# A change to a kernel

A Trainium2 kernel in Tile. Each change is traced through the code before it is run; then its result is given, and at the end why.

## The inputs

From the reference program:

~~~python
kernel_name = 'mk_adaln_ffn_d1_seqx_r4_6cd185'
~~~

The reference program's inputs, by name, type and shape:

~~~text
x: float32 [64, 64, 1024]
itok_B_0_15: int32 [64]
L0_cond_weights: float32 [16, 64, 64]
L0_ffn_qweight: int32 [1024, 768]
L0_ffn_weight_scale: float32 [1024, 1]
L0_ffn_weight_zero_point: float32 [1024, 1]
L0_ffn_bias: float32 [1024]
~~~

## The kernel

This version passes the check below.

~~~python
from contextlib import ExitStack
import concourse.bass as bass
import concourse.tile as tile
from concourse import mybir
from concourse.bass import ds, ts
from concourse._compat import with_exitstack
F32 = mybir.dt.float32
FPR = mybir.dt.float32r
F16 = mybir.dt.float16
BF = mybir.dt.bfloat16
I32 = mybir.dt.int32
I16 = mybir.dt.int16
AF = mybir.ActivationFunctionType
ALU = mybir.AluOpType
AX = mybir.AxisListType
QMID = 32.0
SUMS = 2.0**-13
LEAST = 2.0**-100
EXPONENT = 0x7F800000
@with_exitstack
def adaln_ffn(ctx: ExitStack, tc: tile.TileContext, x, cond, cw, qw, ws, wz, bias, out):
    nc = tc.nc
    B, C, T = x.shape
    _, NK, D = cw.shape
    N = qw.shape[1]
    P = 128
    NP = B // 2
    KT = T // P
    LO, HI = slice(0, C), slice(C, P)
    xf = x.rearrange("(i j) c t -> (j c) i t", j=2)
    of = out.rearrange("(i j) c t -> (j c) i t", j=2)
    NG = NP // 2
    PLAIN = 2
    const = ctx.enter_context(tc.tile_pool(name="const", bufs=1))
    xp = ctx.enter_context(tc.tile_pool(name="xp", bufs=5))
    ap = ctx.enter_context(tc.tile_pool(name="ap", bufs=2))
    hp = ctx.enter_context(tc.tile_pool(name="hp", bufs=2))
    sp = ctx.enter_context(tc.tile_pool(name="sp", bufs=4))
    qp = ctx.enter_context(tc.tile_pool(name="qp", bufs=2))
    ps_h = ctx.enter_context(tc.tile_pool(name="ps_h", bufs=1, space=bass.MemoryType.PSUM))
    ps_o = ctx.enter_context(tc.tile_pool(name="ps_o", bufs=2, space=bass.MemoryType.PSUM))
    ps_s = ctx.enter_context(tc.tile_pool(name="ps_s", bufs=2, space=bass.MemoryType.PSUM))
    order = ctx.enter_context(tc.manual_schedule())
    low = ctx.enter_context(nc.allow_low_precision("bounds of magnitudes alone"))
    xts = {}
    def new_x(g):
        xts[g] = xp.tile([P, 2, T], F32, name="xt")
    def load_x(g):
        new_x(g)
        nc.sync.dma_start(xts[g], xf[:, 2 * g : 2 * g + 2, :])
    cb = const.tile([P, B], I32, name="cb")
    nc.sync.dma_start(cb, cond.partition_broadcast(P))
    one = const.tile([P, 2], F32, name="one")
    nc.vector.memset(one, 0.0)
    nc.scalar.activation(one, one, AF.Copy, bias=1.0)
    wbd = const.tile([P, 2 * PLAIN, P], F32, name="wbd")
    nc.gpsimd.memset(wbd, 0.0)
    qrs = {}
    def load_q(kt):
        qrs[kt] = qp.tile([P, N], I32, name="qr", bufs=KT)
        nc.sync.dma_start(qrs[kt], qw[ts(kt, P), :])
    def load_pair(p):
        g, i = divmod(p, 2)
        if i == 0:
            new_x(g)
        nc.sync.dma_start(xts[g][:, i, :], xf[:, p, :])
    def load_wbd(p, eng):
        for j, h in enumerate((LO, HI)):
            e = eng[j]
            k = e.value_load(cb[0:1, 2 * p + j : 2 * p + j + 1], min_val=0, max_val=NK - 1)
            e.dma_start(wbd[h, p, ts(j, D)], cw[:, ds(k, 1), :].rearrange("c o d -> c (o d)"))
    w32 = const.tile([P, NK, D], F32, name="w32")
    zsb = const.tile([P, N], F32, name="zsb")
    scb = const.tile([P, N], F32, name="scb")
    bib = const.tile([P, N], F32, name="bib")
    load_pair(0)
    load_q(0)
    load_wbd(0, (nc.sync, nc.scalar))
    load_pair(1)
    load_wbd(1, (nc.sync, nc.scalar))
    for kt in range(1, KT):
        load_q(kt)
    load_pair(2)
    load_wbd(2, (nc.sync, nc.sync))
    load_pair(3)
    load_wbd(3, (nc.sync, nc.sync))
    nc.sync.dma_start(scb, ws.rearrange("n o -> (n o)").partition_broadcast(P))
    nc.sync.dma_start(zsb, wz.rearrange("n o -> (n o)").partition_broadcast(P))
    for h in (LO, HI):
        nc.sync.dma_start(w32[h], cw)
    nc.sync.dma_start(bib, bias.partition_broadcast(P))
    load_x(2)
    load_x(3)
    ones = const.tile([P, P], BF, name="ones")
    nc.gpsimd.memset(ones, 0.0)
    for h in (LO, HI):
        nc.gpsimd.memset(ones[h, h], SUMS)
    field = const.tile([P, 1], I32, name="field")
    nc.gpsimd.iota(field, pattern=[[1, 1]], base=0, channel_multiplier=1)
    shift = const.tile([P, 1], I32, name="shift")
    nc.vector.tensor_scalar(field, field, 3, None, ALU.bitwise_and)
    nc.vector.tensor_scalar(shift, field, 1, 6, ALU.is_equal, ALU.mult)
    kio = const.tile([P, NK], I32, name="kio")
    nc.gpsimd.iota(kio, pattern=[[1, NK]], base=0, channel_multiplier=0)
    def powers(sums, up, down, pool):
        at_least = pool.tile([P, sums.shape[1]], F32, name="at_least")
        nc.vector.tensor_scalar(at_least, sums, LEAST, None, ALU.max)
        nc.vector.tensor_scalar(
            down.bitcast(I32), at_least.bitcast(I32), EXPONENT, EXPONENT, ALU.bitwise_and, ALU.bitwise_xor
        )
        nc.vector.tensor_scalar(up.bitcast(I32), at_least.bitcast(I32), EXPONENT, None, ALU.bitwise_and)
    qT = const.tile([P, KT, N], FPR, name="qT")
    qis = {}
    def unpack(kt):
        qis[kt] = qp.tile([P, N], I32, name="qi", bufs=3)
        nc.vector.tensor_scalar(qis[kt], qrs[kt], shift[:, 0:1], 63, ALU.arith_shift_right, ALU.bitwise_and)
    def centre(kt, eng):
        if eng is nc.scalar:
            nc.scalar.activation(qT[:, kt, :], qis[kt], AF.Copy, bias=-QMID)
        else:
            nc.vector.tensor_scalar(qT[:, kt, :], qis[kt], -QMID, None, ALU.add)
    tab = const.tile([P, NK, 2, D], F16, name="tab")
    wup_of = {}
    def weights_1():
        wl1 = const.tile([P, NK], BF, name="wl1")
        nc.vector.tensor_reduce(wl1, w32, AX.X, ALU.add, apply_absolute_value=True)
        wup_of[0] = wl1
    def weights_bounds():
        pw = ps_s.tile([P, NK], F32, name="pw", tag="s")
        nc.tensor.matmul(pw, lhsT=ones, rhs=wup_of[0], start=True, stop=True)
        wup_of[0] = pw
    def weights_2():
        wup = const.tile([P, NK], F32, name="wup")
        wdn = const.tile([P, NK], F32, name="wdn")
        powers(wup_of[0], wup, wdn, const)
        wsc = const.tile([P, NK, D], F32, name="wsc")
        nc.vector.tensor_tensor(wsc, w32, wdn.unsqueeze(2).to_broadcast([P, NK, D]), ALU.mult)
        nc.scalar.copy(tab[:, :, 0, :], wsc)
        wup_of[0], wup_of[1] = wup, wsc
    def weights_low():
        nc.vector.tensor_tensor(tab[:, :, 1, :], wup_of[1], tab[:, :, 0, :], ALU.subtract)
    cp = const.tile([P, NP], I32, name="cp")
    wupb = const.tile([P, NP], F32, name="wupb")
    hot = const.tile([P, NP, NK], F32, name="hot")
    def weights_4():
        cbv = cb.rearrange("p (i j) -> p i j", j=2)
        for j, h in enumerate((LO, HI)):
            nc.vector.tensor_copy(cp[h], cbv[h, :, j])
        nc.vector.tensor_tensor(
            hot, cp.unsqueeze(2).to_broadcast([P, NP, NK]), kio.unsqueeze(1).to_broadcast([P, NP, NK]), ALU.is_equal
        )
    def weights_3():
        nc.vector.tensor_tensor(hot, hot, wup_of[0].unsqueeze(1).to_broadcast([P, NP, NK]), ALU.mult)
        nc.vector.tensor_reduce(wupb, hot, AX.X, ALU.add)
    wsts = {}
    def select(g):
        for p in (2 * g, 2 * g + 1):
            wst = sp.tile([P, 2, 2, D], F16, name="wst")
            for j in range(2):
                k = nc.gpsimd.value_load(cb[0:1, 2 * p + j : 2 * p + j + 1], min_val=0, max_val=NK - 1)
                nc.gpsimd.tensor_copy(wst[:, :, j, :], tab[:, ds(k, 1), :, :].rearrange("p o a d -> p (o a) d"))
            wsts[p] = wst
    st = {g: {"u": one} for g in range(PLAIN)}
    def magnitudes(g, i):
        if i == 0:
            st[g] = {
                "l1": sp.tile([P, 2], BF, name="l1"),
                "xs": sp.tile([P, 2], F32, name="xs"),
                "hf": ap.tile([P, 2, T], F16, name="hf", bufs=1),
                "lf": ap.tile([P, 2, T], F16, name="lf"),
                "xa": ap.tile([P, 2, 2, T], F16, name="xa"),
            }
        junk = ap.tile([P, T], BF, name="junk", bufs=1)
        nc.scalar.activation(junk, xts[g][:, i, :], AF.Abs, accum_out=st[g]["l1"][:, i : i + 1])
    def bounds(g, sl=slice(0, 2)):
        pl = ps_s.tile([P, 2], F32, name="pl", tag="s")
        nc.tensor.matmul(pl[:, sl], lhsT=ones, rhs=st[g]["l1"][:, sl], start=True, stop=True)
        st[g]["pl"] = pl
    def scales(g, sl=slice(0, 2)):
        if "up" not in st[g]:
            st[g]["up"] = sp.tile([P, 2], F32, name="up")
            st[g]["down"] = sp.tile([P, 2], F32, name="down")
            st[g]["u"] = sp.tile([P, 2], F32, name="u")
        powers(st[g]["pl"][:, sl], st[g]["up"][:, sl], st[g]["down"][:, sl], sp)
    def unscales(g):
        nc.vector.scalar_tensor_tensor(
            st[g]["u"], st[g]["up"], 0.25, wupb[:, 2 * g : 2 * g + 2], ALU.mult, ALU.mult
        )
    def split(g, i):
        xt, down, hf, lf = xts[g][:, i, :], st[g]["down"][:, i : i + 1], st[g]["hf"][:, i, :], st[g]["lf"][:, i, :]
        nc.scalar.activation(hf, xt, AF.Copy, scale=down, accum_out=st[g]["xs"][:, i : i + 1])
        nc.vector.scalar_tensor_tensor(lf, xt, down, hf, ALU.mult, ALU.subtract)
    def stack_low(g, sl=slice(0, 2)):
        lf, xa = st[g]["lf"], st[g]["xa"]
        nc.sync.dma_start(xa[HI, sl, 0, :], lf[LO, sl, :])
        nc.sync.dma_start(xa[LO, sl, 1, :], lf[HI, sl, :])
    def stack_high(g, sl=slice(0, 2)):
        hf, xa = st[g]["hf"], st[g]["xa"]
        nc.scalar.copy(xa[LO, sl, 0, :], hf[LO, sl, :])
        nc.scalar.copy(xa[HI, sl, 1, :], hf[HI, sl, :])
    def split_sums(g):
        xs = st[g]["xs"]
        xh = sp.tile([P, 2, 2], F16, name="xh")
        for j, (h, o) in enumerate(((LO, HI), (HI, LO))):
            nc.scalar.copy(xh[h, :, j], xs[h, :])
            nc.vector.tensor_tensor(xh[o, :, j], xs[h, :], xh[h, :, j], ALU.subtract)
        st[g]["xh"] = xh
    hs_of = {}
    def feature_sums(g):
        xh = st[g]["xh"]
        pu = ps_s.tile([P, 2, 2], F32, name="pu", tag="s")
        for i in range(2):
            for a in range(2):
                nc.tensor.matmul(
                    pu[:, i, :],
                    lhsT=wsts[2 * g + i][:, a].rearrange("p j d -> p (j d)"),
                    rhs=xh[:, i, :],
                    start=(a == 0),
                    stop=(a == 1),
                )
        st[g]["pu"] = pu
    def unscale_sums(g):
        hs = sp.tile([P, 2], F32, name="hs")
        for j, h in enumerate((LO, HI)):
            nc.vector.tensor_tensor(hs[h, :], st[g]["pu"][h, :, j], st[g]["u"][h, :], ALU.mult)
        hs_of[g] = hs
    def plain_sums(g, i):
        if i == 0:
            st[g]["xs"] = sp.tile([P, 2], F32, name="xs")
        junk = ap.tile([P, T], BF, name="junk", bufs=1)
        nc.scalar.activation(junk, xts[g][:, i, :], AF.Copy, accum_out=st[g]["xs"][:, i : i + 1])
    def plain_feature_sums(g):
        pu = ps_s.tile([P, 2], F32, name="pu0", tag="s")
        for i in range(2):
            nc.tensor.matmul(
                pu[:, i : i + 1], lhsT=wbd[:, 2 * g + i, :], rhs=st[g]["xs"][:, i : i + 1], start=True, stop=True
            )
        st[g]["pu"] = pu
    def plain_unscale_sums(g):
        hs = sp.tile([P, 2], F32, name="hs")
        nc.vector.tensor_copy(hs, st[g]["pu"])
        hs_of[g] = hs
    hs_pair = {}
    def stage1_products(p):
        g, i = divmod(p, 2)
        pool, tag = (ps_o, "po") if p == 1 else (ps_h, "ph")
        ph = pool.tile([P, KT, 2, D], F32, name="ph", tag=tag)
        pf = ph.rearrange("p k j d -> p k (j d)")
        for kt in range(KT):
            if g < PLAIN:
                nc.tensor.matmul(pf[:, kt, :], lhsT=xts[g][:, i, ts(kt, P)], rhs=wbd[:, p, :], start=True, stop=True)
                continue
            for j in range(2):
                for a in range(2):
                    nc.tensor.matmul(
                        ph[:, kt, j, :],
                        lhsT=st[g]["xa"][:, i, j, ts(kt, P)],
                        rhs=wsts[p][:, a, j, :],
                        start=(a == 0),
                        stop=(a == 1),
                    )
        return pf
    def stage1_high(p, pf):
        hh = hp.tile([P, KT, P], FPR, name="hh")
        nc.scalar.copy(hh, pf)
        hs_pair[p] = [pf, hh]
    def stage1_low(p):
        pf, hh = hs_pair[p]
        hl = hp.tile([P, KT, P], FPR, name="hl")
        nc.vector.tensor_tensor(hl, pf, hh.bitcast(F32), ALU.subtract)
        hs_pair[p] = (hh, hl)
    def stage1(p):
        stage1_high(p, stage1_products(p))
        stage1_low(p)
    def add_bias(p):
        g, i = divmod(p, 2)
        xt = xts[g]
        nc.gpsimd.tensor_tensor(xt[:, i, :], xt[:, i, :], bib, ALU.add)
    def add_zero_point(p):
        g, i = divmod(p, 2)
        xt = xts[g]
        nc.vector.scalar_tensor_tensor(xt[:, i, :], zsb, hs_of[g][:, i : i + 1], xt[:, i, :], ALU.mult, ALU.add)
    pos = {}
    def stage2(p, nh, cols=None, po=None):
        if po is None and p not in pos:
            pos[p] = ps_o.tile([P, N], F32, name="po", tag="po")
        po = pos[p] if po is None else po
        cols = ts(nh, 512) if cols is None else cols
        at = cols if po.shape[1] == N else slice(0, po.shape[1])
        for kt in range(KT):
            for k in range(2):
                nc.tensor.matmul(
                    po[:, at],
                    lhsT=hs_pair[p][k][:, kt, :],
                    rhs=qT[:, kt, cols],
                    start=(kt == 0 and k == 0),
                    stop=(kt == KT - 1 and k == 1),
                )
    def stage2_tiles(p, kts):
        if p not in pos:
            pos[p] = ps_o.tile([P, N], F32, name="po", tag="po")
        for kt in kts:
            for k in range(2):
                for nh in range(2):
                    nc.tensor.matmul(
                        pos[p][:, ts(nh, 512)],
                        lhsT=hs_pair[p][k][:, kt, :],
                        rhs=qT[:, kt, ts(nh, 512)],
                        start=(kt == 0 and k == 0),
                        stop=(kt == KT - 1 and k == 1),
                    )
    def scale_out(p, cols=slice(0, N), po=None):
        g, i = divmod(p, 2)
        po = pos[p][:, cols] if po is None else po
        nc.vector.scalar_tensor_tensor(po, po, st[g]["u"][:, i : i + 1], scb[:, cols], ALU.mult, ALU.mult)
    def add_out(p, cols=slice(0, N), po=None):
        g, i = divmod(p, 2)
        xt = xts[g]
        po = pos[p][:, cols] if po is None else po
        nc.vector.tensor_tensor(xt[:, i, cols], po, xt[:, i, cols], ALU.add)
        nc.sync.dma_start(of[:, p, cols], xt[:, i, cols])
    def finish(p):
        scale_out(p)
        add_out(p)
    pc = ps_s.tile([P, P], F32, name="pc", tag="s")
    for _ in range(40):
        nc.tensor.matmul(pc, lhsT=ones, rhs=ones, start=True, stop=True)
    unpack(0)
    centre(0, nc.scalar)
    ph0 = stage1_products(0)
    ph1 = stage1_products(1)
    stage1_high(0, ph0)
    stage1_low(0)
    unpack(1)
    centre(1, nc.vector)
    stage1_high(1, ph1)
    stage1_low(1)
    stage2_tiles(0, range(0, 2))
    unpack(2)
    centre(2, nc.scalar)
    unpack(3)
    centre(3, nc.scalar)
    stage2_tiles(1, range(0, 2))
    stage2_tiles(0, range(2, 4))
    unpack(4)
    centre(4, nc.scalar)
    unpack(5)
    centre(5, nc.scalar)
    stage2_tiles(1, range(2, 4))
    stage2_tiles(0, range(4, 6))
    unpack(6)
    centre(6, nc.scalar)
    unpack(7)
    centre(7, nc.vector)
    stage2_tiles(0, range(6, 8))
    plain_sums(0, 0)
    plain_sums(0, 1)
    plain_feature_sums(0)
    plain_unscale_sums(0)
    ph2 = stage1_products(2)
    stage2_tiles(1, range(4, 8))
    weights_4()
    stage1_high(2, ph2)
    stage1_low(2)
    scale_out(0)
    nc.vector.tensor_scalar(zsb, zsb, -1.0, QMID, ALU.mult, ALU.add)
    nc.vector.tensor_tensor(zsb, zsb, scb, ALU.mult)
    add_zero_point(0)
    plain_sums(1, 0)
    plain_sums(1, 1)
    add_bias(0)
    add_bias(1)
    add_out(0)
    plain_feature_sums(1)
    ph3 = stage1_products(3)
    scale_out(1)
    stage1_high(3, ph3)
    add_zero_point(1)
    add_out(1)
    stage1_low(3)
    weights_1()
    weights_bounds()
    weights_2()
    weights_3()
    weights_low()
    magnitudes(2, 0)
    magnitudes(2, 1)
    select(2)
    bounds(2)
    stage2(2, 0)
    stage2(2, 1)
    scales(2)
    plain_unscale_sums(1)
    add_bias(2)
    add_bias(3)
    unscales(2)
    split(2, 0)
    split(2, 1)
    stack_low(2)
    add_zero_point(2)
    add_zero_point(3)
    load_x(4)
    stack_high(2)
    split_sums(2)
    magnitudes(3, 0)
    magnitudes(3, 1)
    add_bias(4)
    add_bias(5)
    select(3)
    stage2(3, 0)
    ph4 = stage1_products(4)
    feature_sums(2)
    bounds(3)
    stage2(3, 1)
    scale_out(2)
    stage1_high(4, ph4)
    add_out(2)
    stage1_low(4)
    scales(3)
    unscales(3)
    unscale_sums(2)
    split(3, 0)
    split(3, 1)
    stack_low(3)
    add_zero_point(4)
    def first_half(g):
        p = 2 * g
        ph = stage1_products(p + 1)
        scale_out(p - 1)
        stage1_high(p + 1, ph)
        add_out(p - 1)
        stage1_low(p + 1)
        if g + 3 < NG:
            load_x(g + 3)
        if g + 1 < NG:
            stack_high(g + 1)
            split_sums(g + 1)
        if g + 2 < NG:
            magnitudes(g + 2, 0)
            magnitudes(g + 2, 1)
        add_zero_point(p + 1)
        if g + 1 < NG:
            add_bias(p + 2)
            add_bias(p + 3)
        if g + 2 < NG:
            select(g + 2)
        stage2(p, 0)
        stage2(p, 1)
    def second_half(g):
        p = 2 * g + 1
        if g + 1 < NG:
            ph = stage1_products(p + 1)
            if g + 2 < NG:
                bounds(g + 2)
            feature_sums(g + 1)
        scale_out(p - 1)
        if g + 2 < NG:
            scales(g + 2)
            unscales(g + 2)
        if g + 1 < NG:
            unscale_sums(g + 1)
            stage1_high(p + 1, ph)
        add_out(p - 1)
        if g + 1 < NG:
            stage1_low(p + 1)
        if g + 2 < NG:
            split(g + 2, 0)
            split(g + 2, 1)
            stack_low(g + 2)
        if g + 1 < NG:
            add_zero_point(p + 1)
            stage2(p, 0)
            stage2(p, 1)
            return
        parts = ((slice(0, 512), ps_o, "po"), (slice(512, 768), ps_h, "ph"), (slice(768, N), ps_o, "po"))
        for cols, pool, tag in parts:
            po = pool.tile([P, cols.stop - cols.start], F32, name="pe", tag=tag)
            stage2(p, None, cols, po)
            scale_out(p, cols, po)
            add_out(p, cols, po)
    for g in range(2, NG):
        first_half(g)
        second_half(g)
_WORDS = [0, 0, 1, 2]
_LAYOUTS = {
    "x": lambda a: a,
    "itok_B_0_15": lambda a: a,
    "L0_cond_weights": lambda a: a.transpose(1, 0, 2),
    "L0_ffn_qweight": lambda a: a.reshape(len(a), -1, 3)[:, :, _WORDS].reshape(len(a), -1).T,
    "L0_ffn_weight_scale": lambda a: a,
    "L0_ffn_weight_zero_point": lambda a: a,
    "L0_ffn_bias": lambda a: a,
}
_OUTS = [((64, 64, 1024), "float32")]
def kernel(**inputs):
    import numpy as _np
    import concourse.bacc as _bacc
    import concourse.tile as _tile
    from concourse import mybir as _mybir
    from concourse.bass_utils import run_bass_kernel_spmd as _run
    nc = _bacc.Bacc("TRN2", target_bir_lowering=False, num_devices=1)
    arrays, args = {}, []
    for name, layout in _LAYOUTS.items():
        a = _np.ascontiguousarray(layout(_np.asarray(inputs[name])))
        arrays[f"in_{name}_dram"] = a
        args.append(nc.dram_tensor(f"in_{name}_dram", a.shape, _mybir.dt.from_np(a.dtype), kind="ExternalInput").ap())
    for i, (shape, dtype) in enumerate(_OUTS):
        dt = _mybir.dt.from_np(_np.dtype(dtype))
        args.append(nc.dram_tensor(f"out_{i}_dram", shape, dt, kind="ExternalOutput").ap())
    with _tile.TileContext(nc) as tc:
        adaln_ffn(tc, *args)
    r = _run(nc, [arrays], core_ids=[0])
    got = tuple(r.results[0][f"out_{i}_dram"] for i in range(len(_OUTS)))
    return got[0]
~~~

## The check

Each version is built for the chip and then run in the instruction-level simulator with its race detector on. The run must end, and the outputs must be finite and agree with the reference within bounds. A version can fail by a data race, a semaphore race, a deadlock, NaN or inf, wrong values, a read of memory that it has not written, or a refusal by the build. The simulator fills memory that was never written with NaN and refuses most reads of bytes that still belong to an earlier tile. Tile gives a tile its slot at its first write; tiles of one tag take their slots in the order in which the code first writes them, while other ready work may be reordered; a deadlock over slots is found when the kernel is built. The race detector takes semaphore waits and drains, with what follows from them, as order. Queue order serves between TensorE's matmuls and transposes, except in the row-tile case below; on another engine it does not order a compute instruction's write after an earlier compute instruction's read, whatever the distance. It also counts as data races, when nothing orders them, two engines on one PSUM bank and 32-partition quadrant, reads included; two matmuls from different row tiles of one tiling mode into one bank and quadrant; and two Pool instructions in which different Q7 cores both read or both write the same 16 partitions, the cores being counted from each operand's start partition. A wait on an engine's compute instruction covers its earlier compute instructions. Most reads of SBUF or PSUM bytes last written under another tensor's name are refused, padding included.

## Change 1, to the kernel above

~~~diff
--- before.py
+++ after.py
@@ -31,6 +31,7 @@
     of = out.rearrange("(i j) c t -> (j c) i t", j=2)
     NG = NP // 2
     PLAIN = 2
+    WARM = 36
     const = ctx.enter_context(tc.tile_pool(name="const", bufs=1))
     xp = ctx.enter_context(tc.tile_pool(name="xp", bufs=5))
     ap = ctx.enter_context(tc.tile_pool(name="ap", bufs=2))
@@ -56,9 +57,10 @@
     wbd = const.tile([P, 2 * PLAIN, P], F32, name="wbd")
     nc.gpsimd.memset(wbd, 0.0)
     qrs = {}
-    def load_q(kt):
-        qrs[kt] = qp.tile([P, N], I32, name="qr", bufs=KT)
-        nc.sync.dma_start(qrs[kt], qw[ts(kt, P), :])
+    def load_q(kt, cols=slice(0, N)):
+        if kt not in qrs:
+            qrs[kt] = qp.tile([P, N], I32, name="qr", bufs=KT)
+        nc.sync.dma_start(qrs[kt][:, cols], qw[ts(kt, P), cols])
     def load_pair(p):
         g, i = divmod(p, 2)
         if i == 0:
@@ -73,23 +75,28 @@
     zsb = const.tile([P, N], F32, name="zsb")
     scb = const.tile([P, N], F32, name="scb")
     bib = const.tile([P, N], F32, name="bib")
+    halves = (slice(0, N // 2), slice(N // 2, N))
     load_pair(0)
-    load_q(0)
+    load_q(0, halves[0])
     load_wbd(0, (nc.sync, nc.scalar))
+    load_q(0, halves[1])
     load_pair(1)
     load_wbd(1, (nc.sync, nc.scalar))
-    for kt in range(1, KT):
+    load_q(1, halves[0])
+    load_q(1, halves[1])
+    for kt in range(2, KT):
         load_q(kt)
     load_pair(2)
     load_wbd(2, (nc.sync, nc.sync))
+    nc.sync.dma_start(scb, ws.rearrange("n o -> (n o)").partition_broadcast(P))
     load_pair(3)
     load_wbd(3, (nc.sync, nc.sync))
-    nc.sync.dma_start(scb, ws.rearrange("n o -> (n o)").partition_broadcast(P))
-    nc.sync.dma_start(zsb, wz.rearrange("n o -> (n o)").partition_broadcast(P))
     for h in (LO, HI):
         nc.sync.dma_start(w32[h], cw)
+    load_pair(4)
+    load_pair(5)
+    nc.sync.dma_start(zsb, wz.rearrange("n o -> (n o)").partition_broadcast(P))
     nc.sync.dma_start(bib, bias.partition_broadcast(P))
-    load_x(2)
     load_x(3)
     ones = const.tile([P, P], BF, name="ones")
     nc.gpsimd.memset(ones, 0.0)
@@ -111,14 +118,17 @@
         nc.vector.tensor_scalar(up.bitcast(I32), at_least.bitcast(I32), EXPONENT, None, ALU.bitwise_and)
     qT = const.tile([P, KT, N], FPR, name="qT")
     qis = {}
-    def unpack(kt):
-        qis[kt] = qp.tile([P, N], I32, name="qi", bufs=3)
-        nc.vector.tensor_scalar(qis[kt], qrs[kt], shift[:, 0:1], 63, ALU.arith_shift_right, ALU.bitwise_and)
-    def centre(kt, eng):
+    def unpack(kt, cols=slice(0, N)):
+        if kt not in qis:
+            qis[kt] = qp.tile([P, N], I32, name="qi", bufs=3)
+        nc.vector.tensor_scalar(
+            qis[kt][:, cols], qrs[kt][:, cols], shift[:, 0:1], 63, ALU.arith_shift_right, ALU.bitwise_and
+        )
+    def centre(kt, eng, cols=slice(0, N)):
         if eng is nc.scalar:
-            nc.scalar.activation(qT[:, kt, :], qis[kt], AF.Copy, bias=-QMID)
+            nc.scalar.activation(qT[:, kt, cols], qis[kt][:, cols], AF.Copy, bias=-QMID)
         else:
-            nc.vector.tensor_scalar(qT[:, kt, :], qis[kt], -QMID, None, ALU.add)
+            nc.vector.tensor_scalar(qT[:, kt, cols], qis[kt][:, cols], -QMID, None, ALU.add)
     tab = const.tile([P, NK, 2, D], F16, name="tab")
     wup_of = {}
     def weights_1():
@@ -186,10 +196,26 @@
         nc.vector.scalar_tensor_tensor(
             st[g]["u"], st[g]["up"], 0.25, wupb[:, 2 * g : 2 * g + 2], ALU.mult, ALU.mult
         )
+    def split_1(g, i):
+        nc.scalar.activation(
+            st[g]["hf"][:, i, :],
+            xts[g][:, i, :],
+            AF.Copy,
+            scale=st[g]["down"][:, i : i + 1],
+            accum_out=st[g]["xs"][:, i : i + 1],
+        )
+    def split_2(g, i):
+        nc.vector.scalar_tensor_tensor(
+            st[g]["lf"][:, i, :],
+            xts[g][:, i, :],
+            st[g]["down"][:, i : i + 1],
+            st[g]["hf"][:, i, :],
+            ALU.mult,
+            ALU.subtract,
+        )
     def split(g, i):
-        xt, down, hf, lf = xts[g][:, i, :], st[g]["down"][:, i : i + 1], st[g]["hf"][:, i, :], st[g]["lf"][:, i, :]
-        nc.scalar.activation(hf, xt, AF.Copy, scale=down, accum_out=st[g]["xs"][:, i : i + 1])
-        nc.vector.scalar_tensor_tensor(lf, xt, down, hf, ALU.mult, ALU.subtract)
+        split_1(g, i)
+        split_2(g, i)
     def stack_low(g, sl=slice(0, 2)):
         lf, xa = st[g]["lf"], st[g]["xa"]
         nc.sync.dma_start(xa[HI, sl, 0, :], lf[LO, sl, :])
@@ -246,6 +272,13 @@
         pool, tag = (ps_o, "po") if p == 1 else (ps_h, "ph")
         ph = pool.tile([P, KT, 2, D], F32, name="ph", tag=tag)
         pf = ph.rearrange("p k j d -> p k (j d)")
+        if p == 0:
+            for j, h in enumerate((LO, HI)):
+                for kt in range(KT):
+                    nc.tensor.matmul(
+                        ph[:, kt, j, :], lhsT=xts[g][h, i, ts(kt, P)], rhs=wbd[h, p, ts(j, D)], start=True, stop=True
+                    )
+            return pf
         for kt in range(KT):
             if g < PLAIN:
                 nc.tensor.matmul(pf[:, kt, :], lhsT=xts[g][:, i, ts(kt, P)], rhs=wbd[:, p, :], start=True, stop=True)
@@ -296,12 +329,12 @@
                     start=(kt == 0 and k == 0),
                     stop=(kt == KT - 1 and k == 1),
                 )
-    def stage2_tiles(p, kts):
+    def stage2_tiles(p, kts, ks=range(2), nhs=range(2)):
         if p not in pos:
             pos[p] = ps_o.tile([P, N], F32, name="po", tag="po")
         for kt in kts:
-            for k in range(2):
-                for nh in range(2):
+            for k in ks:
+                for nh in nhs:
                     nc.tensor.matmul(
                         pos[p][:, ts(nh, 512)],
                         lhsT=hs_pair[p][k][:, kt, :],
@@ -319,11 +352,14 @@
         po = pos[p][:, cols] if po is None else po
         nc.vector.tensor_tensor(xt[:, i, cols], po, xt[:, i, cols], ALU.add)
         nc.sync.dma_start(of[:, p, cols], xt[:, i, cols])
-    def finish(p):
-        scale_out(p)
-        add_out(p)
+    def accumulate(p):
+        g, i = divmod(p, 2)
+        nc.vector.tensor_tensor(xts[g][:, i, :], pos[p], xts[g][:, i, :], ALU.add)
+    def store(p):
+        g, i = divmod(p, 2)
+        nc.sync.dma_start(of[:, p, :], xts[g][:, i, :])
     pc = ps_s.tile([P, P], F32, name="pc", tag="s")
-    for _ in range(40):
+    for _ in range(WARM):
         nc.tensor.matmul(pc, lhsT=ones, rhs=ones, start=True, stop=True)
     unpack(0)
     centre(0, nc.scalar)
@@ -331,82 +367,88 @@
     ph1 = stage1_products(1)
     stage1_high(0, ph0)
     stage1_low(0)
-    unpack(1)
-    centre(1, nc.vector)
+    unpack(1, halves[0])
+    unpack(1, halves[1])
     stage1_high(1, ph1)
+    centre(1, nc.scalar, halves[0])
+    centre(1, nc.scalar, halves[1])
     stage1_low(1)
-    stage2_tiles(0, range(0, 2))
+    stage2_tiles(0, [0])
+    stage2_tiles(1, [0], [0])
+    stage2_tiles(0, [1], range(2), [0])
+    stage2_tiles(1, [1], [0], [0])
+    stage2_tiles(0, [1], range(2), [1])
+    stage2_tiles(1, [1], [0], [1])
+    stage2_tiles(1, [0], [1])
+    stage2_tiles(1, [1], [1])
     unpack(2)
     centre(2, nc.scalar)
     unpack(3)
     centre(3, nc.scalar)
-    stage2_tiles(1, range(0, 2))
-    stage2_tiles(0, range(2, 4))
-    unpack(4)
-    centre(4, nc.scalar)
-    unpack(5)
-    centre(5, nc.scalar)
-    stage2_tiles(1, range(2, 4))
-    stage2_tiles(0, range(4, 6))
-    unpack(6)
-    centre(6, nc.scalar)
-    unpack(7)
-    centre(7, nc.vector)
-    stage2_tiles(0, range(6, 8))
+    stage2_tiles(0, [2])
+    stage2_tiles(1, [2])
+    stage2_tiles(0, [3])
+    stage2_tiles(1, [3])
+    for kt in range(4, KT):
+        unpack(kt)
+        centre(kt, nc.scalar)
+        stage2_tiles(0, [kt])
+    weights_4()
     plain_sums(0, 0)
     plain_sums(0, 1)
+    ph2 = stage1_products(2)
+    stage2_tiles(1, range(4, 8))
+    scale_out(0)
+    accumulate(0)
+    stage1_high(2, ph2)
+    stage1_low(2)
+    plain_sums(1, 0)
+    plain_sums(1, 1)
+    weights_1()
+    weights_bounds()
+    stage2(2, 0)
+    magnitudes(2, 0)
+    magnitudes(2, 1)
+    bounds(2)
+    ph3 = stage1_products(3)
+    stage2(2, 1)
+    scale_out(1)
+    accumulate(1)
+    weights_2()
+    scales(2)
+    split_1(2, 0)
+    weights_low()
+    split_2(2, 0)
+    stage1_high(3, ph3)
+    stage1_low(3)
+    stack_low(2, slice(0, 1))
+    split_1(2, 1)
+    split_2(2, 1)
+    stack_low(2, slice(1, 2))
+    stack_high(2)
+    split_sums(2)
+    select(2)
+    add_bias(0)
+    add_bias(1)
+    add_bias(2)
+    add_bias(3)
+    select(3)
+    magnitudes(3, 0)
+    magnitudes(3, 1)
+    nc.vector.tensor_scalar(zsb, zsb, -1.0, QMID, ALU.mult, ALU.add)
+    nc.vector.tensor_tensor(zsb, zsb, scb, ALU.mult)
     plain_feature_sums(0)
     plain_unscale_sums(0)
-    ph2 = stage1_products(2)
-    stage2_tiles(1, range(4, 8))
-    weights_4()
-    stage1_high(2, ph2)
-    stage1_low(2)
-    scale_out(0)
-    nc.vector.tensor_scalar(zsb, zsb, -1.0, QMID, ALU.mult, ALU.add)
-    nc.vector.tensor_tensor(zsb, zsb, scb, ALU.mult)
+    plain_feature_sums(1)
+    plain_unscale_sums(1)
+    weights_3()
+    unscales(2)
+    add_zero_point(2)
     add_zero_point(0)
-    plain_sums(1, 0)
-    plain_sums(1, 1)
-    add_bias(0)
-    add_bias(1)
-    add_out(0)
-    plain_feature_sums(1)
-    ph3 = stage1_products(3)
-    scale_out(1)
-    stage1_high(3, ph3)
+    store(0)
     add_zero_point(1)
-    add_out(1)
-    stage1_low(3)
-    weights_1()
-    weights_bounds()
-    weights_2()
-    weights_3()
-    weights_low()
-    magnitudes(2, 0)
-    magnitudes(2, 1)
-    select(2)
-    bounds(2)
-    stage2(2, 0)
-    stage2(2, 1)
-    scales(2)
-    plain_unscale_sums(1)
-    add_bias(2)
-    add_bias(3)
-    unscales(2)
-    split(2, 0)
-    split(2, 1)
-    stack_low(2)
-    add_zero_point(2)
-    add_zero_point(3)
+    store(1)
     load_x(4)
-    stack_high(2)
-    split_sums(2)
-    magnitudes(3, 0)
-    magnitudes(3, 1)
-    add_bias(4)
-    add_bias(5)
-    select(3)
     stage2(3, 0)
     ph4 = stage1_products(4)
     feature_sums(2)
@@ -419,9 +461,12 @@
     scales(3)
     unscales(3)
     unscale_sums(2)
+    add_bias(4)
+    add_bias(5)
     split(3, 0)
     split(3, 1)
     stack_low(3)
+    add_zero_point(3)
     add_zero_point(4)
     def first_half(g):
         p = 2 * g
~~~

### Trace

1. The hunks, in order.
- `WARM = 36`: warm-up count.
- `load_q` takes `cols`; tag `qr`, tile made once per `kt`.
- Loads reordered: `qrs[0]` and `qrs[1]` in halves, `scb` earlier, `load_x(2)` becomes `load_pair(4)` and `load_pair(5)`, `zsb` later.
- `unpack` and `centre` take `cols`; tag `qi` (bufs 3), `qT`.
- `split` is cut into `split_1` and `split_2`.
- `stage1_products(0)`: 64-row matmuls into `ph` (tag `ph`, `ps_h`).
- `stage2_tiles` takes `ks`, `nhs`; tag `po`.
- `finish` removed; `accumulate` and `store` added; `range(WARM)`.
- Main sequence reordered: stage-2 flags, tags `po`, `ph`, `s`, `xt`, `wst`, `hh`, `hl`, `xs`, and accesses to `xts[0]`, `xts[1]`, `zsb`.
- `add_bias(4)`, `add_bias(5)`, `add_zero_point(3)` move later.

2. Shapes. The output is (64, 64, 1024), so B = 64, C = 64, T = 1024, KT = 8. `ts(j, D)` fills the 128 columns of `wbd`, so D = 64. `bib` is added to `xt[:, i, :]`, so N = 1024. `ph` is 8·2·64·4 = 4096 bytes per partition, two banks of 2 KiB. One `kt` takes 512 bytes, so kt 0–3 lie in bank A and kt 4–7 in bank B. PSUM use is 2 + 4 + 2 = 8 banks, unchanged.

3. The new matmuls for p = 0: `ph[:, kt, j, :], lhsT=xts[g][h, i, ts(kt, P)], rhs=wbd[h, p, ts(j, D)]`.
- j = 0: both operands start at partition 0 with K = 64. kt = 0 writes bytes 0–255 (A), kt = 3 bytes 1536–1791 (A), kt = 4 bytes 2048–2303 (B), kt = 7 bytes 3584–3839 (B).
- j = 1: both operands start at partition 64. kt = 0 writes bytes 256–511 (A), kt = 4 bytes 2304–2559 (B), kt = 7 bytes 3840–4095 (B).
- Every output covers partitions 0–127, all four quadrants.

Are the values right? `wbd` is zero off its diagonal blocks, so the 64-row product equals the old 128-row one. Each matmul has `start=True, stop=True`, and all 16 blocks are written before `stage1_high(0, ph0)`. The arithmetic holds.

4. Are these two row tiles? The Trainium skill, "TensorE: Matmul & The Clock Gate", states that the row position follows the start partition of `lhsT` and `rhs`, and that matmuls in distinct row groups run concurrently. So j = 0 is row tile 0 and j = 1 is row tile 64, both 64 rows by 128 columns, one tiling mode. Both write banks A and B in every quadrant of the same tile `ph`.

5. Does anything order j = 1 after j = 0? The check states that queue order does not serve between two matmuls from different row tiles of one tiling mode into one bank and quadrant.
- The first j = 1 matmul reads `xts[0]` (one DMA) and `wbd[HI, 0, 64:128]`, loaded on `nc.scalar`. Its wait is on that DMA's semaphore.
- That DMA depends on `cb` and the `wbd` memset, not on any matmul, so nothing follows from it about the j = 0 matmuls.
- The loop holds no wait, drain or other engine's instruction between the two halves, and the bytes are disjoint, so no data dependency links them. Tile gives two TensorE instructions queue order only, and a separate PSUM tile per row tile is not used here.
- The loop order puts four matmuls between (j = 0, kt = 3) and (j = 1, kt = 0), both in bank A. Distance is not among the orders the detector takes.

The Trainium skill, "PSUM — Partial Sum Buffer", states that different row tiles cannot use one bank at once and that software must synchronise them. The pair (j = 0, kt = 0..3) and (j = 1, kt = 0) is an unordered bank conflict, and bank B repeats it at kt = 4.

6. Loads. The halves of `qrs[0]` cover columns 0–511 and 512–1023, both before the full `unpack(0)`. `unpack(1, ...)` and `centre(1, ...)` cover both halves. `load_pair(4)` calls `new_x(2)` and `load_pair(5)` fills i = 1. Tag `xt` holds groups 0–4 in 5 slots. `load_x(5)` in `first_half(2)` needs group 0's slot, freed by `store(0)` and `store(1)`, which come earlier.

7. Stage-2 flags. For p = 0, `[0]` opens both banks with kt 0, k 0; kt 1 is added per half; kt 2–7 follow. For p = 1, `stage2_tiles(1, [0], [0])` opens both banks. Then (1, k0, nh0), (1, k0, nh1), (0, k1, both), (1, k1, both), kt 2, 3 and 4–7. Each bank gets 16 matmuls, with `start` on the first only.

8. Slots. Can a first write wait on something later?
- `po`: `ph1`, `pos[0]`, then `pos[1]` after `stage1_low(1)` frees `ph1`. `pos[2]` follows `accumulate(0)`, `pos[3]` follows `accumulate(1)`, `pos[4]` follows `add_out(2)`.
- `s` (2 slots): `pw` takes the second, `pl(2)` takes that of `pc`. `weights_2` and `scales(2)` free them before `pu0` twice, each read at once by `plain_unscale_sums`.
- `ph`: `ph3` follows `stage1_low(2)`, `ph4` follows `stage1_low(3)`.
- `hh`, `hl` (2 slots): pair 2 follows the last stage-2 read of pair 0, pair 3 follows `stage2_tiles(1, range(4, 8))`.
- `hf` (1 slot): `split(3, 0)` follows `stack_high(2)`.
- `xs` (4 slots): groups 0–3; group 4 follows `plain_feature_sums(0)`.

Each release precedes the write that needs it, so no cycle forms.

9. In-place updates of `xt`. `plain_sums(0, ·)` precede `accumulate(0)` and `accumulate(1)`. `plain_sums(1, ·)` and `stage1_products(3)` precede `add_bias(2)` and `add_bias(3)`. `add_bias(4)` follows `split(2)`. Pairs 0 and 1 get product, bias and zero point before `store`. `add_zero_point(2)` precedes `add_out(2)`; `add_zero_point(3)` precedes `add_out(3)` in `first_half(2)`. The `zsb` transform precedes every `add_zero_point`. Only the order of fp32 additions changes.

10. Weights. `select(2)` follows `weights_low`, which completes `tab`. `weights_3` follows `weights_4` and `weights_2`, and `unscales(2)` follows it. `stack_low(2, slice(0, 1))` reads only the half of `lf` that `split_2(2, 0)` wrote. No read meets unwritten bytes.

11. Weighing. Operands at partition 0 and 64 are legal row positions, space does not grow, and slots, flags and values close in steps 6–10. The one fault is in steps 4–5: two row tiles of one mode writing the same banks and quadrants of `ph` with no wait between them. It does not depend on the schedule and falls at the first real matmuls. A pass would need a wait that the printed lines do not call for. The forecast is a data race, as a PSUM bank conflict in `stage1_products(0)`.

Verdict before the run: it fails with a data race (chance of passing: 12 in 100).

### Result

The version failed with a data race.

~~~text
PsumBankConflict: PSUM bank conflict (core 0): PE WRITE(ph_265) and the earlier PE WRITE(ph_265) both use PSUM bank 0, partitions 0-31, and nothing orders them: the earlier instruction is PE instruction #76 and engine PE is only synchronized with PE instructions through #0. PSUM collision: two Tensor Engine matmuls from different row tiles (stationary operands at SBUF partitions 0 and 64, tiling mode 64x128) write the same PSUM bank quadrant (partitions 0-127 and 0-127) without ordering. The PE array runs different row tiles of one tiling mode concurrently; on trn2 this is NRT error 1004 (PSUM_COLLISION) at 4 or more fp32 columns per matmul and silently wrong sums at 1-2 columns.
Prior Instruction I-269 :  PE Matmult out=[dt.float32@ph_265_set+384:[[1024, 128], [1, 64]]] in=[dt.float32@wbd_89_set:[[512, 64], [1, 64]], dt.float32@xt_95_set+384:[[2048, 64], [1, 128]]] start_tensor_calc=True stop_tensor_calc=True tile_size=(64, 128) tile_position=(0, 0) 
Current Instruction I-274 :  PE Matmult wait:S[DMAHW3_49]>=16 out=[dt.float32@ph_265_set+64:[[1024, 128], [1, 64]]] in=[dt.float32@wbd_89_set+32832:[[512, 64], [1, 64]], dt.float32@xt_95_set+131072:[[2048, 64], [1, 128]]] start_tensor_calc=True stop_tensor_calc=True tile_size=(64, 128) tile_position=(64, 0) 
~~~

## Trying a fix

Steps 4 and 5 found it: I-269 is (j = 0, kt = 3) at `ph` element 384, I-274 is (j = 1, kt = 0) at 64, both in bank 0. The repair gives each row tile its own bank; storing j outside kt does so without more space.

~~~diff
--- before.py
+++ after.py
@@ -271,5 +271,5 @@
         g, i = divmod(p, 2)
         pool, tag = (ps_o, "po") if p == 1 else (ps_h, "ph")
-        ph = pool.tile([P, KT, 2, D], F32, name="ph", tag=tag)
+        ph = pool.tile([P, 2, KT, D] if p == 0 else [P, KT, 2, D], F32, name="ph", tag=tag)
         pf = ph.rearrange("p k j d -> p k (j d)")
         if p == 0:
@@ -277,7 +277,7 @@
                 for kt in range(KT):
                     nc.tensor.matmul(
-                        ph[:, kt, j, :], lhsT=xts[g][h, i, ts(kt, P)], rhs=wbd[h, p, ts(j, D)], start=True, stop=True
+                        ph[:, j, kt, :], lhsT=xts[g][h, i, ts(kt, P)], rhs=wbd[h, p, ts(j, D)], start=True, stop=True
                     )
-            return pf
+            return ph
         for kt in range(KT):
             if g < PLAIN:
@@ -296,10 +296,19 @@
     def stage1_high(p, pf):
         hh = hp.tile([P, KT, P], FPR, name="hh")
-        nc.scalar.copy(hh, pf)
+        if p == 0:
+            for j in range(2):
+                nc.scalar.copy(hh[:, :, ts(j, D)], pf[:, j, :, :])
+        else:
+            nc.scalar.copy(hh, pf)
         hs_pair[p] = [pf, hh]
     def stage1_low(p):
         pf, hh = hs_pair[p]
         hl = hp.tile([P, KT, P], FPR, name="hl")
-        nc.vector.tensor_tensor(hl, pf, hh.bitcast(F32), ALU.subtract)
+        if p == 0:
+            for j in range(2):
+                cols = ts(j, D)
+                nc.vector.tensor_tensor(hl[:, :, cols], pf[:, j, :, :], hh[:, :, cols].bitcast(F32), ALU.subtract)
+        else:
+            nc.vector.tensor_tensor(hl, pf, hh.bitcast(F32), ALU.subtract)
         hs_pair[p] = (hh, hl)
     def stage1(p):
~~~

For p = 0 each j now takes 8·64·4 = 2048 bytes, one whole bank, so the two row tiles share none. The tile stays at two banks. `stage1_high` and `stage1_low` put each half back into its 64 columns of every kt, so stage 2 sees the old layout. The new risks are the strided halves and a later fault hidden by this early one; the slots and flags recounted in steps 7 and 8 make that unlikely. Chance of passing: 86 in 100.

The patched version passed the check.

The run confirms that one bank per row tile cures the fault, and that steps 6 to 10 hide no second failure in this check; the patched version was not run on a chip. A bank for each row tile is one repair, not the only one: a wait between the two row tiles, or the old 128-row matmul, would also remove the conflict. The patch adds no order between the row tiles and keeps the 64-row matmuls and the rest of the change. It gives up the single copy and the single subtraction of pair 0, which become two each. No other printed matmul is cut into row tiles.

## Why change 1 failed

The deciding rule is from the Trainium skill, "PSUM — Partial Sum Buffer": different row tiles may not use one bank at the same time, and software must order them. Before the change, `rhs=wbd[:, p, :]` spanned all 128 rows as one tile, and the zero blocks of `wbd` kept `LO` and `HI` apart.

The rule holds on a chip too: at 64 columns per matmul an overlap gives error 1004. Four bank-B matmuls lie between the reported pair, and whether the two overlap on a chip was not tested.

The trace in hindsight. Steps 3 to 5 decided it, and they hold: two row tiles of one mode, the same bank, and only a DMA wait on the first j = 1 matmul.

Step 5 rested on the builder adding no wait between TensorE writes to disjoint bytes; the single wait on I-274 settles that. The printed message names bank 0 alone; the repeat in the second bank is not in it.

To carry over. When a change splits a 128-row matmul into matmuls whose operands start at different partitions, compute the PSUM bank and quadrant of each output. Disjoint columns and queue order do not separate two row tiles of one tiling mode that write one bank and quadrant; a bank for each row tile, or a wait between them, does.
